# Graph network with GIN, gated, convolution and edge-feature passes over edges

A Trainium2 kernel in raw Bass, and a series of changes to it. Each change is traced through the code, then its result is given.

Eight passes walk 1563 rows of 128 edges each. In every pass `gather` on the Pool engine fetches rows by indirect DMA into the 300-row ring `RINGF`, in 157 batches of at most ten whose completions count on two semaphores, one for even and one for odd batches. In the first seven passes the sync engine turns those counts into `batch_in` and hands ring space back through `ring_free`; the tensor engine multiplies the rows with one-hot matrices and the vector engine adds the products into per-node sums, while `positions` interleaves the dense stages two blocks at a time. In the last pass Pool raises `batch_in` itself, `join` on the vector engine reads the ring, and `e_joined` frees it. All order between engines comes from explicit semaphore waits.

## The inputs

The reference program's inputs, by name, type and shape:

~~~text
x: float32 [12500, 64]
src: int32 [200000]
dst: int32 [200000]
edge_type_4: int32 [200000]
edge_weight: float32 [200000]
L0_gnn_W1: float32 [64, 64]
L0_gnn_b1: float32 [64]
L0_gnn_W2: float32 [64, 64]
L0_gnn_b2: float32 [64]
L1_gnn_W: float32 [4, 64, 64]
L1_gnn_b: float32 [4, 64]
L1_gnn_w_ih: float32 [192, 64]
L1_gnn_w_hh: float32 [192, 64]
L1_gnn_b_ih: float32 [192]
L1_gnn_b_hh: float32 [192]
L2_gnn_W1: float32 [64, 64]
L2_gnn_b1: float32 [64]
L2_gnn_W2: float32 [64, 64]
L2_gnn_b2: float32 [64]
L3_gnn_W: float32 [64, 128]
L3_gnn_b: float32 [64]
L3_gnn_gamma: float32 [64]
L3_gnn_beta: float32 [64]
~~~

## The kernel

This version passes the check below. Parts that the changes do not touch are left out, as marked.

~~~python
import math
from contextlib import ExitStack
import concourse.bass as bass
from concourse import mybir
F32 = mybir.dt.float32
I32 = mybir.dt.int32
BF16 = mybir.dt.bfloat16
ALU = mybir.AluOpType
ACT = mybir.ActivationFunctionType
AX_X = mybir.AxisListType.X
P = 128
N = 12500
E = 200000
D = 64
TYPES = 4
STEPS = 4
SLOPE = 0.3
EPS = 1e-5
CH = 2
NB = -(-N // P)
NBX = NB + 2 * CH
NCH = NB // CH
ROWS = -(-E // P)
VISITS = ROWS - 1 + NB
VT = -(-VISITS // P)
GRP = 10
HALF = GRP // 2
PITCH = D + 1
BANK = 512
GROUPS = VISITS // GRP
SPAN = GROUPS // 2
SLOTS = SPAN + NCH
RING = 30
RING_ROWS = RING * GRP
BATCHES = -(-ROWS // GRP)
ODD_BATCHES = BATCHES // 2
IN_ROWS = [ROWS - ODD_BATCHES * GRP, ODD_BATCHES * GRP]
REACH = (GRP - 1 + NB - 1) // GRP + 1
BY_GRP = (6554, 16)
BY_SPAN = (3277, 16)
BY_RING = (874, 18)
GIN, GATED, MIXED, CONV, LAST, EDGE = 0, (1, 2, 3), 4, 5, 6, 7
WRITES_SUMS = {GIN: 0, 1: 0, 2: 0, 3: 0, MIXED: 4, CONV: 1}
SUMS_AT = [1]
for _n in range(EDGE):
    SUMS_AT.append(SUMS_AT[-1] + GROUPS + (SLOTS if _n in WRITES_SUMS else 0))
STAT_CH = 14
STAT = -(-GROUPS // STAT_CH) * STAT_CH
QUADS = -(-GRP // 4)
LPG = 4 * QUADS
CHUNK_AT, FREE_AT, LAST_AT, APART_AT = 256, 512, 768, 800
LOADS = 21
S_MEAN, S_VAR, S_ROOT, S_SCALE, S_MIDST, S_TMP, S_SIGN = range(7)
HOLD = 4
TINY = 1e-20
PIECES = [(0, 42), (42, 74), (74, 92), (92, 98)]
FAR = 1 << 20
# ... lines 58 to 64 left out
def gnn_kernel(nc, x, dst_rows, src_cols, type_cols, row_ends, batch_ends, L0_W1, L0_b1, L0_W2, L0_b2, L1_Wt, L1_b,
               L1_wih, L1_whh, L1_bih, L1_bhh, L2_W1, L2_b1, L2_W2, L2_b2, L3_Wt, L3_b, L3_gamma, L3_beta, out):
    def dram(name, shape, dt):
        return nc.dram_tensor(name, shape, dt).ap()
# ... lines 69 to 78 left out
    with ExitStack() as ctx:
        def sb(name, shape, dt=F32):
            return ctx.enter_context(nc.sbuf_tensor(name, shape, dt))
        def sem(name):
            return ctx.enter_context(nc.semaphore(name))
        def sems(*names):
            return [sem(n) for n in names]
        def cut(t, at, shape):
            names = "abcd"[:len(shape)]
            lens = dict(zip(names[1:], shape[1:]))
            return t[:, at:at + math.prod(shape)].rearrange(f"p ({' '.join(names)}) -> p {' '.join(names)}", **lens)
        ps = ctx.enter_context(nc.psum_tensor("ps", [P, 8 * BANK], F32))
        RINGF = sb("RINGF", [P, RING_ROWS * PITCH])
        A = sb("A", [P, NBX * P])
        DLOC = sb("DLOC", [P, VT * P])
        IDX = sb("IDX", [P, VT * P], I32)
        IDX4 = sb("IDX4", [P, VT * P], I32)
        LISTS = sb("LISTS", [P, GROUPS * LPG], I32)
        OH = sb("OH", [P, 2, GRP, P])
        TEMP = sb("TEMP", [P, 4736])
        ZERO = sb("ZERO", [1, BANK], BF16)
        CNT = sb("CNT", [P, NBX])
        DINV = sb("DINV", [P, NBX])
        SA = sb("SA", [P, NBX])
        SB = sb("SB", [P, NBX])
        IDENT = sb("IDENT", [P, P])
        IOTAR = sb("IOTAR", [P, P])
        VIS = sb("VIS", [P, VT])
        BND = sb("BND", [P, NB])
        ENDS = sb("ENDS", [P, VT], I32)
        ENDF = sb("ENDF", [P, VT])
        CNTB = sb("CNTB", [P, NB])
        TS = sb("TS", [P, NB])
        IOB = sb("IOB", [P, NB])
        BJ = sb("BJ", [P, VT])
        BJ128 = sb("BJ128", [P, VT])
        TJF = sb("TJF", [P, VT])
        TJ = sb("TJ", [P, VT], I32)
        BT = sb("BT", [VT, P], I32)
        WHEN = sb("WHEN", [P, 2, NCH], I32)
        TWICE = sb("TWICE", [P, NCH])
        TURN = sb("TURN", [P, NCH], I32)
        HITS = sb("HITS", [P, 2, NCH])
        DUE = sb("DUE", [P, 2])
        LASTROW = sb("LASTROW", [P, BATCHES], I32)
        ONES = sb("ONES", [P, P])
        NONE = sb("NONE", [P, CH, D])
        XS = sb("XS", [P, 2, CH, D])
        XIN = sb("XIN", [P, 2, CH, D])
        EPSC = sb("EPSC", [P, 1])
        WG = sb("WG", [P, 4 * D])
        BG = sb("BG", [1, 2, 4 * D])
        BG3 = sb("BG3", [PITCH, CH * 4 * D], BF16)
        ONE16 = sb("ONE16", [PITCH, P], BF16)
        WT = sb("WT", [PITCH, TYPES * D])
# ... lines 134 to 139 left out
        BC = sb("BC", [P, 5, D])
        ST = sb("ST", [P, 7, D])
        Af = A[:, :]
        A3 = Af.rearrange("p (b f) -> p b f", f=P)
        SUMS, FEAT = A3[:, 0:NB, 0:D], A3[:, 0:NB, D:P]
# ... lines 145 to 147 left out
        FIRST, CHUNK, FREE, LASTS, APART = (MORE[:, at:at + n] for at, n in (
            (0, GROUPS), (CHUNK_AT, SLOTS), (FREE_AT, BATCHES), (LAST_AT, 2), (APART_AT, SLOTS // 2)))
        PICK = cut(TEMP, 0, [2, CH, P])
        XG = cut(TEMP, 512, [2, CH * P])
        XT = cut(TEMP[0:PITCH, :], 1024, [2, CH * P])
        R1 = cut(TEMP[0:PITCH, :], 1536, [2, CH * P])
        RZ = cut(TEMP, 2048, [2, CH, P])
        NN = cut(TEMP, 2560, [2, CH, D])
        NEXT = cut(TEMP, 2816, [2, CH, D])
        DZ = cut(TEMP, 3072, [CH, D])
        CEN = cut(TEMP, 3200, [2, CH, D])
        SQ = cut(TEMP, 3456, [CH, D])
        TW = cut(TEMP, 3584, [2, CH * TYPES * D])
        LN = cut(TEMP, 4608, [2, 4, CH])
        OHf = OH[:, :, :, :].rearrange("p a u e -> p (a u e)")
        BELOW = cut(TEMP, 0, [NB, VT])
        EB = OHf[:, 0:VT * P].bitcast(I32).rearrange("p (g e) -> p g e", g=VT)
        DL16 = OHf[:, VT * P:VT * P + VT * P // 2].bitcast(BF16).rearrange("p (g e) -> p g e", g=VT)
        DVIS = cut(TEMP, 0, [VT, P])
        LOW = RINGF[:, NB * D:NB * D + VT * P].bitcast(I32)
        BLK = TEMP[0:1, 0:VT * P].bitcast(I32)
        VROW = TEMP[0:1, VT * P:VT * P + VISITS].bitcast(I32).rearrange("a (g u) -> a g u", u=GRP)
        KTMP = OHf[0:1, 0:VISITS].bitcast(I32).rearrange("a (g u) -> a g u", u=GRP)
        MASK = IDX4[:, :].bitcast(F32)
        AT = SLOT1
        OTS = cut(TEMP, 0, [2, GRP, P])
        DROW = TEMP[:, 2 * GRP * P:3 * GRP * P].bitcast(BF16).rearrange("p (h u e) -> p h u e", h=2, u=GRP)
        TOTALS = cut(TEMP, 3 * GRP * P, [2, P])
        JOINED, SQUARED = (OHf[:, k * 2 * GRP * D:(k + 1) * 2 * GRP * D].rearrange(
            "p (h u f) -> p h u f", h=2, u=GRP) for k in range(2))
        LOADED, ACTED, REST = (cut(RINGF, k * HOLD * GRP * D, [HOLD, GRP, D]) for k in range(3))
        MOVED = cut(RINGF, 14 * GRP * D + NB * D, [2, GRP, D])
# ... lines 180 to 183 left out
        SHORT = TEMP[:, 1536:1536 + GRP * P].bitcast(BF16).rearrange("p (h u e) -> p h u e", h=2, u=GRP)
        OH16 = OHf.bitcast(BF16).rearrange("p (k u e) -> p k u e", k=HOLD, u=GRP)
        def bank(k):
            return ps[:, k * BANK:(k + 1) * BANK]
# ... lines 188 to 201 left out
        ps_mid = bank(6)[:, 0:D]
        ends_in, x_in, w_in, typ_in, more_in = sems("ends_in", "x_in", "w_in", "typ_in", "more_in")
        iota_done, vnum_set, dve_done, below, totals, rows_known, rows_in = sems(
            "iota_done", "vnum_set", "dve_done", "below", "totals", "rows_known", "rows_in")
        cols_done, turned, tabled, blk_out, blk_in, loc_set, dloc_cast, dloc_out, due_set, due_turned = sems(
            "cols_done", "turned", "tabled", "blk_out", "blk_in", "loc_set", "dloc_cast", "dloc_out", "due_set",
            "due_turned")
        centred, squared, varred, rooted, normed, idx_set, table_out = sems(
            "centred", "squared", "varred", "rooted", "normed", "idx_set", "table_out")
        pool_go = sem("pool_go")
        weights_set, root_deg, more_clear, at_in = sems("weights_set", "root_deg", "more_clear", "at_in")
        rows_gated = sems("rows_gated0", "rows_gated1")
        rows_other = sems("rows_other0", "rows_other1")
        onehot = sems("onehot0", "onehot1")
        batch_in, ring_free, product, sums, table_ready = sems(
            "batch_in", "ring_free", "product", "sums", "table_ready")
        s_picked, s_turned, s_copied, s_gated = sems("s_picked", "s_turned", "s_copied", "s_gated")
        s_relu, s_hidden, s_sig, s_pre, s_tanh, s_mix = sems(
            "s_relu", "s_hidden", "s_sig", "s_pre", "s_tanh", "s_mix")
        s_xs, s_sum, s_cen, s_sq, s_root, s_rstd, s_feat = sems(
            "s_xs", "s_sum", "s_cen", "s_sq", "s_root", "s_rstd", "s_feat")
        s_turned2, s_copied2, s_made, s_typed, s_conv = sems(
# ... lines 224 to 232 left out
        e_turned, e_picked, e_joined, e_squared, e_counted = (
            sem(f"e_{n}") for n in ("turned", "picked", "joined", "squared", "counted"))
        e_moved, e_acted, e_rest, e_low, e_product, e_added = (
            sem(f"e_{n}") for n in ("moved", "acted", "rest", "low", "product", "added"))
        e_zeroed, e_weighed = sems("e_zeroed", "e_weighed")
        result, stored = sems("result", "stored")
        block = ctx.enter_context(nc.Block())
        def rows_of(n):
            return (rows_gated, n - 1) if 1 <= n <= STEPS else (rows_other, max(0, n - STEPS))
        def positions(eng, span, *stages):
            for p in range(SLOTS + max(lag for lag, _ in stages)):
                if p < SPAN:
                    span(p)
                for lag, stage in stages:
                    if 0 <= p - lag < SLOTS:
                        stage(p - lag, (p - lag) % 2, (p - lag) // 2, p >= SPAN)
        def groups_in_fours(body):
            def of(eng):
                for g in range(GROUPS):
                    body(g, g % 2, g % HOLD, g // 2, g // HOLD)
            return of
        def later(v, least=1):
            return not isinstance(v, int) or v >= least
        def group_cols(t, g):
            return t[:, bass.ds(g * GRP, GRP)]
        def chunk_of(t, c):
            return t[:, bass.ds(c, CH), :]
        def by_block(table, width):
            return table.rearrange("(p b t) f -> p b (t f)", p=P, b=NBX, t=width // D)
        @block.sync
        def _(sp):
# ... lines 264 to 292 left out
            for n in range(EDGE):
                rows, turn = rows_of(n)
                def come(h, count):
                    sp.wait_ge(rows[h], turn * (16 * IN_ROWS[h]) + count * 16)
                    sp.sem_inc(batch_in, 1)
                def free(b):
                    groups = sp.value_load(FREE[:, bass.ds(b - RING, 1)], min_val=1, max_val=GROUPS)
                    sp.wait_ge(product, n * GROUPS + groups)
                    sp.sem_inc(ring_free, 1)
                for i in range(0, RING // 2 - 1):
                    for h in range(2):
                        come(h, i * GRP + GRP)
                for i in range(RING // 2 - 1, ODD_BATCHES - 1):
                    for h in range(2):
                        come(h, i * GRP + GRP)
                        free(2 * i + h + 2)
                come(0, ODD_BATCHES * GRP)
                free(BATCHES - 1)
                come(1, IN_ROWS[1])
                come(0, IN_ROWS[0])
                for h in range(2):
                    count = sp.value_load(LASTS[:, h:h + 1], min_val=16, max_val=8 * SLOTS)
# ... lines 315 to 320 left out
            def load_row(g, h):
                sp.dma_start(DROW[:, h, :, :].rearrange("p u e -> p (u e)"),
                             dloc_dram[bass.ds(g * GRP, GRP), :].rearrange("u e -> (u e)").partition_broadcast(P)
                             ).then_inc(drow_in[h], 16)
            def keep(g, h):
                sp.wait_ge(e_joined, g + 1)
                sp.dma_start(kept[:, bass.ds(g * GRP, GRP), :], JOINED[:, h, :, :]).then_inc(kept_out[h], 16)
            def load_and_keep(g, h):
                sp.wait_ge(e_turned, g - 1)
                load_row(g, h)
                keep(g - 2, h)
            for h in range(2):
                sp.wait_ge(sent[h], EDGE * (8 * SLOTS))
            for h in range(2):
                load_row(h, h)
# ... lines 336 to 340 left out
            def load_back(g, k):
                sp.dma_start(LOADED[:, k, :, :], kept[:, bass.ds(g * GRP, GRP), :]).then_inc(kept_in[k], 16)
            def load_group(g, h, k, i, q):
                if later(g, HOLD):
                    sp.wait_ge(e_moved, g - HOLD + 1)
                    load_back(g, k)
            for g in range(HOLD):
                sp.wait_ge(kept_out[g % 2], (g // 2 + 1) * 16)
                load_back(g, g)
            for h in range(2):
                sp.wait_ge(kept_out[h], SPAN * 16)
            for h in range(2):
                sp.wait_ge(x_out[h], SLOTS * 16)
# ... lines 354 to 360 left out
        def _(pool):
# ... lines 362 to 369 left out
            nc.gpsimd.iota(LASTROW[:, :], [[GRP, BATCHES]], base=GRP - 1, channel_multiplier=0).then_inc(vnum_set, 1)
            pool.wait_ge(rows_known, 1)
            for g in range(VT):
                nc.gpsimd.indirect_dma_start(
                    out=EB[:, g, :], out_offset=None, in_=dst_rows,
                    in_offset=bass.IndirectOffsetOnAxis(ap=TJ[:, g:g + 1], axis=0)).then_inc(rows_in, 16)
            def gather(n, table, index, pitch):
                rows, turn = rows_of(n)
                for b in range(BATCHES):
                    h = b % 2
                    if b >= 1:
                        pool.wait_ge(rows[1 - h], turn * (16 * IN_ROWS[1 - h]) + ((b + 1) // 2) * (16 * GRP))
                        pool.sem_inc(batch_in if n == EDGE else pool_go, 1)
                    if b >= RING and n < EDGE:
                        pool.wait_ge(ring_free, n * (BATCHES - RING) + b - RING + 1)
                        pool.sem_inc(pool_go, 1)
                    elif b >= RING:
                        pool.wait_ge(e_joined, min(b - RING + REACH, GROUPS))
                        pool.sem_inc(pool_go, 1)
                    for k in range(b * GRP, min((b + 1) * GRP, ROWS)):
                        at = (k % RING_ROWS) * pitch
                        nc.gpsimd.indirect_dma_start(
                            out=RINGF[:, at:at + D], out_offset=None, in_=table,
                            in_offset=bass.IndirectOffsetOnAxis(ap=index[:, k:k + 1], axis=0)
                        ).then_inc(rows[h], 16)
                if n == EDGE:
                    pool.wait_ge(rows[0], (turn + 1) * (16 * IN_ROWS[0]))
                    pool.sem_inc(batch_in, 1)
            pool.wait_ge(idx_set, 1)
            pool.wait_ge(table_out, 16)
            gather(GIN, tab_gin, IDX, PITCH)
            for n in (*GATED, MIXED):
                pool.wait_ge(table_ready, 2 * n)
                gather(n, tab_gated[n % 2], IDX4, D)
            pool.wait_ge(table_ready, 2 * CONV)
            gather(CONV, tab_gcn[0], IDX, D)
            pool.wait_ge(table_ready, 2 * LAST)
            gather(LAST, tab_gcn[1], IDX, D)
            pool.wait_ge(table_ready, 2 * EDGE)
            gather(EDGE, tab_edge, IDX, D)
            def low(g, k):
                pool.wait_ge(e_rest, g + 1)
                nc.gpsimd.tensor_tensor(LOW16[:, k, :, :], REST[:, k, :, :], MID16[:, k, :, :], ALU.subtract
                                        ).then_inc(e_low, 1)
            def split(g, h, k, i, q):
                pool.wait_ge(e_acted, g + 1)
                nc.gpsimd.tensor_tensor(REST[:, k, :, :], ACTED[:, k, :, :], HIGH16[:, k, :, :], ALU.subtract
                                        ).then_inc(e_rest, 1)
# ... lines 418 to 422 left out
        def _(act):
# ... lines 424 to 436 left out
            def no_groups(p):
                pass
            def copied(n, rows):
                def stage(s, odd, i, tail):
                    act.wait_ge(s_turned, n * SLOTS + s + 1)
                    if later(s, 2) or n:
                        act.wait_ge(s_gated, n * SLOTS + s - 1)
                    nc.scalar.copy(XG[0:rows, odd, :], ps_t[0:rows, :]).then_inc(s_copied, 1)
                return stage
            def copied2(n, func):
                def stage(s, odd, i, tail):
                    act.wait_ge(s_turned2, n * SLOTS + s + 1)
                    if later(s, 2) or n:
                        act.wait_ge(s_made, n * SLOTS + s - 1)
                    nc.scalar.activation(XT[0:D, odd, :], ps_t2[0:D, :], func).then_inc(s_copied2, 1)
                return stage
            def hidden(s, odd, i, tail):
# ... lines 454 to 456 left out
                nc.scalar.activation(R1[0:D, odd, :], ps_hid[odd], ACT.Relu, bias=B01[:, 0:1]).then_inc(s_relu, 1)
            def spread(turn):
                def stage(s, odd, i, tail):
                    act.wait_ge(s_cen, turn * SLOTS + s + 1)
                    for k in range(CH):
                        nc.scalar.activation(SQ[:, k, :], CEN[:, odd, k, :], ACT.Square, scale=0.125,
                                             accum_out=LN[:, odd, 1, k:k + 1]).then_inc(s_sq, 1)
                return stage
            def root(turn):
                def stage(s, odd, i, tail):
                    act.wait_ge(s_sq, (turn * SLOTS + s + 1) * CH)
                    nc.scalar.activation(LN[:, odd, 2, :], LN[:, odd, 1, :], ACT.Sqrt, bias=EPSC[:, 0:1]).then_inc(s_root, 1)
                return stage
            def gates(n):
                def stage(s, odd, i, tail):
                    act.wait_ge(s_gated, n * SLOTS + s + 1)
                    nc.scalar.activation(RZ[:, odd, :, :], ps_gate[odd][:, :, 0:2 * D], ACT.Sigmoid).then_inc(s_sig, 1)
                return stage
            def bent(n):
                def stage(s, odd, i, tail):
                    act.wait_ge(s_pre, ((n - 1) * SLOTS + s) * 2 + 2)
                    nc.scalar.activation(ps_gate[odd][:, :, 0:D], NN[:, odd, :, :], ACT.Tanh).then_inc(s_tanh, 1)
                return stage
            def fetch(s, odd, i, tail):
# ... lines 481 to 483 left out
                nc.scalar.dma_start(XIN[:, odd, :, :], chunk_of(x_gin, c)).then_inc(x_come[odd], 16)
            def store(table, turn):
                def stage(s, odd, i, tail):
                    c = act.value_load(CHUNK[:, bass.ds(s, 1)], min_val=0, max_val=NB + CH)
                    act.wait_ge(s_xs, turn * SLOTS + s + 1)
                    nc.scalar.dma_start(chunk_of(table, c), XS[:, odd, :, :]).then_inc(x_out[odd], 16)
                return stage
            def send(n, table, width, done, turn):
                def stage(s, odd, i, tail):
                    c = act.value_load(CHUNK[:, bass.ds(s, 1)], min_val=0, max_val=NB + CH)
                    act.wait_ge(done, turn * SLOTS + s + 1)
                    nc.scalar.dma_start(chunk_of(by_block(table, width), c),
                                        TW[:, odd, 0:CH * width].rearrange("p (c f) -> p c f", c=CH)
                                        ).then_inc(sent[odd], 16)
                return stage
            def typed(n):
                def stage(s, odd, i, tail):
                    act.wait_ge(s_made, n * SLOTS + s + 1)
                    if later(s, 2) or n:
                        act.wait_ge(sent[odd], n * (8 * SLOTS) + i * 16)
                    nc.scalar.copy(TW[:, odd, :], bank(7)).then_inc(s_typed, 1)
# ... lines 505 to 518 left out
            def shorten(p):
                for h in range(2):
                    g = 2 * p + h
                    act.wait_ge(onehot[h], CONV * SPAN + p + 1)
                    if later(p, 1):
                        act.wait_ge(short_out[h], p * 16)
# ... lines 525 to 531 left out
            def square(g, h):
                act.wait_ge(e_joined, g + 1)
                nc.scalar.activation(SQUARED[:, h, :, :], JOINED[:, h, :, :], ACT.Square).then_inc(e_squared, 1)
# ... lines 535 to 539 left out
            def load_short(g, k):
                nc.scalar.dma_start(OH16[:, k, :, :], shorts[:, bass.ds(g * GRP, GRP), :]).then_inc(short_in[k], 16)
            act.wait_ge(e_counted, GROUPS)
            for h in range(2):
                act.wait_ge(kept_out[h], SPAN * 16)
            for g in range(HOLD):
                load_short(g, g)
# ... lines 547 to 549 left out
            def weigh(b):
                nc.scalar.activation(A3[:, bass.ds(b, 1), D:P], ST[:, S_SCALE:S_SCALE + 1, :], ACT.Copy,
                                     scale=CNT[:, bass.ds(b, 1)]).then_inc(e_weighed, 1)
# ... lines 553 to 566 left out
        def _(pe):
            pe.wait_ge(below, 1)
            nc.tensor.matmul(ps[:, 0:NB], ONES[:, :], CNTB[:, :], start=True, stop=True).then_inc(totals, 1)
            pe.wait_ge(due_set, 1)
            for k in range(2):
# ... lines 572 to 587 left out
            def zero(base):
                for k in range(2):
                    nc.tensor.matmul(ps[:, base + k * BANK:base + k * BANK + HALF * PITCH], ZERO[:, 0:P],
                                     ZERO[:, 0:HALF * PITCH], start=True, stop=True)
            def accumulate(base, place, width, onehots_, rows_):
                return nc.tensor.matmul(ps[:, base:][:, bass.ds(place, width)], onehots_, rows_, start=False,
                                        stop=False, skip_group_check=True)
            def products(n, width, slots, pitch):
                def group(p, h):
# ... lines 597 to 599 left out
                    needed = pe.value_load(LOC[:, bass.ds(g * LPG + GRP, 1)], min_val=1, max_val=BATCHES)
                    pe.wait_ge(onehot[h], n * SPAN + p + 1)
                    zero(base)
                    pe.wait_ge(batch_in, n * BATCHES + needed)
                    for u in range(GRP):
                        ins = accumulate(base, at[u], width, OH[:, h, u, :], RINGF[:, bass.ds(rows[u], width)])
                    ins.then_inc(product, 1)
                def span(p):
                    for h in range(2):
                        group(p, h)
                return span
            def turn(n, width, lag):
                def stage(s, odd, i, tail):
                    pe.wait_ge(s_picked, n * SLOTS + s + 1)
                    if later(s) or n:
                        pe.wait_ge(s_copied, n * SLOTS + s)
                    if later(s, lag + 1) or n:
                        pe.wait_ge(s_copied2, n * SLOTS + (max(0, s - lag) if isinstance(s, int) else s - lag))
                    for k in range(CH):
                        ins = nc.tensor.transpose(ps_t[0:width, k * P:(k + 1) * P], PICK[:, odd, k, 0:width],
                                                  IDENT[:, :])
                    ins.then_inc(s_turned, 1)
                return stage
            def turn2(n, lag=None):
                def stage(s, odd, i, tail):
                    pe.wait_ge(s_feat, n * SLOTS + s + 1)
                    if later(s) or n:
                        pe.wait_ge(s_copied2, n * SLOTS + s)
                    if lag is not None:
                        turns = min(s + lag + 1, SLOTS) if isinstance(s, int) else s + lag + 1
                        pe.wait_ge(s_copied, n * SLOTS + turns)
                    for k in range(CH):
                        ins = nc.tensor.transpose(ps_t2[0:D, k * P:(k + 1) * P], NEXT[:, odd, k, :], IDENT[:, :])
                    ins.then_inc(s_turned2, 1)
                return stage
            def hidden(s, odd, i, tail):
                pe.wait_ge(s_copied, s + 1)
                if later(s, 2):
                    pe.wait_ge(s_xs, s - 1)
                nc.tensor.matmul(ps_hid[odd], W01[:, :], XG[0:D, odd, :], start=True, stop=True).then_inc(s_gated, 1)
            def mlp_out(s, odd, i, tail):
                pe.wait_ge(s_relu, s + 1)
                for k in range(CH):
                    ins = nc.tensor.matmul(ps_x[odd][:, k, :], R1[:, odd, k * P:(k + 1) * P], W02[:, :], start=True,
                                           stop=True)
                ins.then_inc(s_hidden, 1)
            def gates(n):
                def stage(s, odd, i, tail):
                    pe.wait_ge(s_copied, n * SLOTS + s + 1)
                    if n == MIXED and later(s, 2):
                        pe.wait_ge(s_xs, SLOTS + s - 1)
                    else:
                        pe.wait_ge(s_feat, n * SLOTS if n == MIXED else n * SLOTS + s - 1)
                    nc.tensor.matmul(bank(5 + odd), ONE16[:, :], BG3[:, :], start=True, stop=True)
                    for k in range(CH):
                        ins = nc.tensor.matmul(ps_gate[odd][:, k, :], XG[:, odd, k * P:(k + 1) * P], WG[:, :],
                                               start=False, stop=False, skip_group_check=True)
                    ins.then_inc(s_gated, 1)
                return stage
            def make(n, out_, rows, weights, done, turn_):
                def stage(s, odd, i, tail):
                    pe.wait_ge(s_copied2, n * SLOTS + s + 1)
                    if later(s) or turn_:
                        pe.wait_ge(done, turn_ * SLOTS + s)
                    for k in range(CH):
                        ins = nc.tensor.matmul(out_[:, k, :], XT[0:rows, odd, k * P:(k + 1) * P], weights,
                                               start=True, stop=True)
                    ins.then_inc(s_made, 1)
                return stage
            pe.wait_ge(tabled, 2)
            pe.wait_ge(loc_set, 1)
            pe.wait_ge(w_in, 16 * LOADS)
            pe.wait_ge(weights_set, 1)
            positions(pe, products(GIN, PITCH, SLOT1, PITCH), (2, mlp_out), (1, hidden), (0, turn(GIN, D, 3)),
                      (4, make(GIN, ps_type, PITCH, WT[:, :], s_typed, GIN)), (3, turn2(GIN, 3)))
            for n in GATED:
# ... lines 676 to 688 left out
            def pick_u(g, h):
                at = load_many(AT, g, (NB - 1) * P)
                pe.wait_ge(e_turned, g + 1)
                if later(g, 2):
                    pe.wait_ge(e_joined, g - 1)
                for u in range(GRP):
                    ins = nc.tensor.matmul(ps_u[:, h, u // HALF, u % HALF, :], OTS[:, h, u, :],
                                           Af[:, D:][:, bass.ds(at[u], D)], start=True, stop=True)
                ins.then_inc(e_picked, 1)
            def total_group(g, h):
                if not isinstance(g, int) or g < GROUPS - 1:
                    pick_u(g + 1, 1 - h)
                pe.wait_ge(e_squared, g + 1)
                for w, table in enumerate((JOINED, SQUARED)):
                    for u in range(0, GRP, 2):
                        ins = nc.tensor.matmul(ps_stat[w][:, bass.ds(2 * g, 2)],
                                               table[:, h, u:u + 2, :].rearrange("p u f -> p (u f)"),
                                               MASK[:, bass.ds(g * GRP + u, 2)], start=False, stop=False,
                                               skip_group_check=True)
                ins.then_inc(e_counted, 1)
            pick_u(0, 0)
            total_group(0, 0)
            for i in range(0, SPAN - 1):
                total_group(2 * i + 1, 1)
                total_group(2 * i + 2, 0)
            total_group(GROUPS - 1, 1)
            pe.wait_ge(stat_wide, 1)
            for w in range(2):
                for u in range(2):
# ... lines 718 to 733 left out
        def _(dve):
            count = [0]
            def link(ins):
                count[0] += 1
                ins.then_inc(dve_done, 1)
                dve.wait_ge(dve_done, count[0])
            V = nc.vector
# ... lines 741 to 767 left out
            def over_f(t):
                return t[:, 0:NB].unsqueeze(2).broadcast_to([P, NB, D])
# ... lines 770 to 782 left out
            link(V.reciprocal(SB[:, 0:NB], SB[:, 0:NB]))
            V.scalar_tensor_tensor(SUMS, H, 0.0, over_f(SB), ALU.max, ALU.mult).then_inc(normed, 1)
            dve.wait_ge(rows_in, 16 * VT)
            for g in range(VT):
# ... lines 787 to 888 left out
            def summed(n, p, tail):
                return SUMS_AT[n] + (GROUPS if tail else 2 * p + 2) + written_before(n, p)
            def sum_edges(n):
                def span(p):
                    for h in range(2):
                        g = 2 * p + h
                        into, counts = window(g)
                        dve.wait_ge(product, n * GROUPS + g + 1)
                        dve.wait_ge(sums, summed(n, p, False) - 2 + h)
                        ins = V.tensor_tensor(into, into, ps_g[:, h, :, :, 0:D], ALU.add)
                        if n == GIN:
                            ins = V.tensor_tensor(counts, counts, ps_g[:, h, :, :, D], ALU.add)
                        ins.then_inc(sums, 1)
                        if not isinstance(p, int) or p < SPAN - 1:
                            if n == CONV:
                                dve.wait_ge(short_set, g + 1)
                            onehots(g + 2, h).then_inc(onehot[h], 1)
                if n == LAST:
                    dve.wait_ge(short_set, GROUPS)
                for h in range(2):
                    onehots(h, h).then_inc(onehot[h], 1)
                return span
            def chunk(s):
                return dve.value_load(CHUNK[:, bass.ds(s, 1)], min_val=0, max_val=NB + CH)
            def sums_of(c):
                return chunk_of(A3, c)[:, :, 0:D]
            def feat_of(c):
                return chunk_of(A3, c)[:, :, D:P]
            def pick(n, clear):
                def stage(s, odd, i, tail):
                    c = chunk(s)
                    if later(s, 2) or n:
                        dve.wait_ge(s_turned, n * SLOTS + s - 1)
                    dve.wait_ge(sums, summed(n, s, tail))
                    width = D if n == GIN else P
                    V.tensor_copy(PICK[:, odd, :, 0:width], chunk_of(A3, c)[:, :, 0:width]).then_inc(s_picked, 1)
                    if clear:
                        dve.wait_ge(s_picked, n * SLOTS + s + 1)
                        V.tensor_copy(sums_of(c), NONE[:, :, :]).then_inc(sums, 1)
                return stage
            def centre(turn, s, odd):
                at = turn * SLOTS + s
                dve.wait_ge(s_xs, at + 1)
                V.tensor_reduce(LN[:, odd, 0, :], XS[:, odd, :, :], AX_X, ALU.add).then_inc(s_sum, 1)
                dve.wait_ge(s_sum, at + 1)
                V.scalar_tensor_tensor(CEN[:, odd, :, :], LN[:, odd, 0, :].unsqueeze(2).broadcast_to([P, CH, D]),
                                       -1.0 / D, XS[:, odd, :, :], ALU.mult, ALU.add).then_inc(s_cen, 1)
            def scaled(n, turn, feat):
                def stage(s, odd, i, tail):
                    into = feat_of(chunk(s)) if feat else None
                    dve.wait_ge(s_root, turn * SLOTS + s + 1)
                    V.reciprocal(LN[:, odd, 3, :], LN[:, odd, 2, :]).then_inc(s_rstd, 1)
                    dve.wait_ge(s_rstd, turn * SLOTS + s + 1)
                    by = LN[:, odd, 3, :].unsqueeze(2).broadcast_to([P, CH, D])
                    if feat:
                        V.scalar_tensor_tensor(into, CEN[:, odd, :, :], 0.0, by, ALU.max, ALU.mult)
                    if later(s, 2) or n:
                        dve.wait_ge(s_turned2, n * SLOTS + s - 1)
                    V.scalar_tensor_tensor(NEXT[:, odd, :, :], CEN[:, odd, :, :], 0.0, by, ALU.max, ALU.mult
                                           ).then_inc(s_feat, 1)
                return stage
            def after_mlp(s, odd, i, tail):
                held = feat_of(chunk(s))
                dve.wait_ge(s_hidden, s + 1)
                if later(s, 2):
                    dve.wait_ge(x_out[odd], i * 16)
                V.scalar_tensor_tensor(XS[:, odd, :, :], ps_x[odd], 0.0, held, ALU.max, ALU.add).then_inc(s_xs, 1)
                centre(0, s, odd)
            def pre(n):
                def stage(s, odd, i, tail):
                    at = ((n - 1) * SLOTS + s) * 2
                    dve.wait_ge(s_sig, (n - 1) * SLOTS + s + 1)
                    V.tensor_tensor(NN[:, odd, :, :], RZ[:, odd, :, 0:D], ps_gate[odd][:, :, 3 * D:4 * D], ALU.mult
                                    ).then_inc(s_pre, 1)
                    dve.wait_ge(s_pre, at + 1)
                    V.tensor_tensor(NN[:, odd, :, :], NN[:, odd, :, :], ps_gate[odd][:, :, 2 * D:3 * D], ALU.add
                                    ).then_inc(s_pre, 1)
# ... lines 966 to 974 left out
                def stage(s, odd, i, tail):
                    feat = feat_of(chunk(s))
                    mixed(n, s, odd, feat, ((n - 1) * SLOTS + s) * 2)
                    V.tensor_tensor(feat, DZ, ps_gate[odd][:, :, 0:D], ALU.add)
                    dve.wait_ge(s_turned2, n * SLOTS + s - 1)
                    V.tensor_tensor(NEXT[:, odd, :, :], DZ, ps_gate[odd][:, :, 0:D], ALU.add).then_inc(s_feat, 1)
                return stage
            def mix_last(s, odd, i, tail):
# ... lines 983 to 990 left out
                V.tensor_copy(feat, XS[:, odd, :, :])
            def convolved(n, turn, lag):
                def stage(s, odd, i, tail):
                    c = chunk(s)
                    by = DINV[:, bass.ds(c, CH)].unsqueeze(2).broadcast_to([P, CH, D])
                    dve.wait_ge(s_made, n * SLOTS + s + 1)
                    dve.wait_ge(sent[odd], n * (8 * SLOTS) + i * 16)
                    dve.wait_ge(sums, SUMS_AT[n] + (GROUPS if tail else 2 * (s + lag) + 2) + s)
                    V.tensor_tensor(sums_of(c), ps_conv, by, ALU.mult).then_inc(sums, 1)
                    V.tensor_tensor(TW[:, odd, 0:CH * D].rearrange("p (c f) -> p c f", c=CH), ps_conv, by, ALU.mult
                                    ).then_inc(s_conv, 1)
                return stage
            def normal(c, to, k, ins_at):
                for b in range(CH):
                    ins = V.scalar_tensor_tensor(to[:, b:b + 1, :], A3[:, bass.ds(c + b, 1), 0:D],
                                                 DINV[:, bass.ds(c + b, 1)], ps_b[k].unsqueeze(1), ALU.mult, ALU.add)
                ins.then_inc(ins_at, 1)
# ... lines 1008 to 1010 left out
                dve.wait_ge(s_turned2, CONV * SLOTS + s - 1)
                normal(c, NEXT[:, odd, :, :], 0, s_feat)
            def last_in(s, odd, i, tail):
                c = chunk(s)
                at = (STEPS - 1) * SLOTS * 2 + SLOTS * 3 + s
                dve.wait_ge(sums, summed(LAST, s, tail))
                dve.wait_ge(s_feat, LAST * SLOTS + s - 1)
                normal(c, CEN[:, odd, :, :], 1, s_mix)
                dve.wait_ge(s_mix, at + 1)
                dve.wait_ge(x_out[odd], SLOTS // 2 * 16 + i * 16)
                V.tensor_tensor(XS[:, odd, :, :], feat_of(c), CEN[:, odd, :, :], ALU.add).then_inc(s_xs, 1)
                centre(2, s, odd)
            def edge_out(s, odd, i, tail):
                c = chunk(s)
                dve.wait_ge(s_made, LAST * SLOTS + s + 1)
                dve.wait_ge(sent[odd], LAST * (8 * SLOTS) + i * 16)
                V.tensor_copy(TW[:, odd, 0:CH * D].rearrange("p (c f) -> p c f", c=CH), ps_vu[:, :, 0:D])
                V.tensor_copy(feat_of(c), ps_vu[:, :, D:P]).then_inc(s_conv, 1)
            positions(dve, sum_edges(GIN), (0, pick(GIN, True)), (3, scaled(GIN, 0, True)), (2, after_mlp))
            for n in GATED:
                dve.wait_ge(s_feat, n * SLOTS)
                positions(dve, sum_edges(n), (0, pick(n, True)), (2, mix(n)), (1, pre(n)))
            dve.wait_ge(s_feat, MIXED * SLOTS)
            dve.wait_ge(root_deg, 1)
            link(V.reciprocal(DINV[:, :], SB[:, :]))
            positions(dve, sum_edges(MIXED), (3, scaled(MIXED, 1, False)), (0, pick(MIXED, False)), (2, mix_last),
                      (1, pre(MIXED)), (4, convolved(MIXED, 0, 4)))
            for k in range(2):
                link(V.tensor_copy(ps_b[k], BC[:, k, :]))
            positions(dve, sum_edges(CONV), (0, conv_in), (1, convolved(CONV, 1, 1)))
            positions(dve, sum_edges(LAST), (1, scaled(LAST, 2, False)), (0, last_in), (2, edge_out))
            dve.wait_ge(s_conv, 3 * SLOTS)
            for h in range(2):
                dve.wait_ge(short_out[h], SPAN * 16)
            V.tensor_copy(ps_lane, VIS[:, 0:1])
            link(V.tensor_scalar(MASK, DLOC[:, :], 0.0, None, ALU.is_ge))
            V.scalar_tensor_tensor(MASK, DLOC[:, :], P - 0.5, MASK, ALU.is_lt, ALU.mult).then_inc(mask_set, 1)
            link(V.tensor_scalar(CNT[:, :], CNT[:, :], 1.0, None, ALU.max))
            link(V.reciprocal(CNT[:, :], CNT[:, :]))
            V.memset(SUMS, 0.0).then_inc(e_added, 1)
# ... lines 1051 to 1056 left out
            def load_rows(g):
                rows = []
                for q in range(QUADS):
                    _, regs = nc.values_load_multi_w_load_instructions(
                        SLOT[:, bass.ds(g * LPG + 4 * q, 4)], engines=[mybir.EngineType.DVE], min_val=0,
                        max_val=(RING_ROWS - 1) * D, skip_runtime_bounds_check_because="rows of the ring")
                    rows += list(regs)
                return rows[:GRP]
            def join(g, h, i):
                rows = load_rows(g)
                needed = dve.value_load(LOC[:, bass.ds(g * LPG + GRP, 1)], min_val=1, max_val=BATCHES)
                dve.wait_ge(e_picked, g + 1)
                if later(g, 2):
                    dve.wait_ge(kept_out[h], i * 16)
                    dve.wait_ge(e_counted, g - 1)
                dve.wait_ge(batch_in, EDGE * BATCHES + needed)
                for u in range(GRP):
                    ins = V.tensor_tensor(JOINED[:, h, u, :], RINGF[:, bass.ds(rows[u], D)],
                                          ps_u[:, h, u // HALF, u % HALF, :], ALU.add)
                ins.then_inc(e_joined, 1)
            turned_onehots(0, 0, 0)
            turned_onehots(1, 1, 0)
            join(0, 0, 0)
            for i in range(1, SPAN):
                turned_onehots(2 * i, 0, i)
                join(2 * i - 1, 1, i - 1)
# ... lines 1083 to 1103 left out
            link(V.tensor_tensor(ST[:, S_VAR, :], ST[:, S_VAR, :], ST[:, S_TMP, :], ALU.subtract))
            V.tensor_scalar(ST[:, S_VAR, :], ST[:, S_VAR, :], 0.0, None, ALU.max).then_inc(stat_var, 1)
            link(V.tensor_tensor(ST[:, S_MEAN, :], ST[:, S_MEAN, :], bias, ALU.add))
            dve.wait_ge(stat_root, 1)
# ... lines 1108 to 1115 left out
            for h in range(2):
                dve.wait_ge(kept_out[h], SPAN * 16)
            def edge_add(g, h):
                into, _ = window(g)
# ... lines 1120 to 1123 left out
            def sum_step(g, h, k, i, q):
# ... lines 1125 to 1130 left out
                if real:
                    dve.wait_ge(e_moved, g + 1)
                    V.scalar_tensor_tensor(ACTED[:, k, :, :], MOVED[:, h, :, :], SLOPE, MOVED[:, h, :, :], ALU.mult,
                                           ALU.max).then_inc(e_acted, 1)
            groups_in_fours(sum_step)(dve)
            for g in range(GROUPS, GROUPS + 2):
# ... lines 1137 to 1146 left out
def kernel(**inputs):
# ... lines 1148 to 1174 left out
    args = {k: nc.dram_tensor(k, v.shape, mybir.dt.from_np(v.dtype), kind="ExternalInput").ap()
            for k, v in arrays.items()}
    out = nc.dram_tensor("out", (P, NB, D), F32, kind="ExternalOutput").ap()
# ... lines 1178 to 1181 left out
~~~

## The check

Each version is built for the chip and then run in the instruction-level simulator with its race detector on. The run must end, and the outputs must be finite and agree with the reference within bounds. A version can fail by a data race (a PSUM bank conflict among them), a semaphore race, a deadlock, NaN or inf, wrong values, a read of memory that it has not written, or a refusal by the build. The simulator fills memory that was never written with NaN and refuses most reads of bytes that still belong to an earlier tile.

## Change 1, to the kernel above

~~~diff
--- before.py
+++ after.py
@@ -377,9 +377,6 @@
                 rows, turn = rows_of(n)
                 for b in range(BATCHES):
                     h = b % 2
-                    if b >= 1:
-                        pool.wait_ge(rows[1 - h], turn * (16 * IN_ROWS[1 - h]) + ((b + 1) // 2) * (16 * GRP))
-                        pool.sem_inc(batch_in if n == EDGE else pool_go, 1)
                     if b >= RING and n < EDGE:
                         pool.wait_ge(ring_free, n * (BATCHES - RING) + b - RING + 1)
                         pool.sem_inc(pool_go, 1)
@@ -388,6 +385,9 @@
                         pool.sem_inc(pool_go, 1)
                     for k in range(b * GRP, min((b + 1) * GRP, ROWS)):
                         at = (k % RING_ROWS) * pitch
+                        if b >= 1 and k % GRP == 1:
+                            pool.wait_ge(rows[1 - h], turn * (16 * IN_ROWS[1 - h]) + ((b + 1) // 2) * (16 * GRP))
+                            pool.sem_inc(batch_in if n == EDGE else pool_go, 1)
                         nc.gpsimd.indirect_dma_start(
                             out=RINGF[:, at:at + D], out_offset=None, in_=table,
                             in_offset=bass.IndirectOffsetOnAxis(ap=index[:, k:k + 1], axis=0)
~~~

The change moves the Pool engine's wait for batch `b - 1`, with its `pool_go` or `batch_in` increment, from ahead of batch `b` to between that batch's first and second rows. Two things are to be checked: whether each count awaited on `rows[1 - h]` can be reached only by rows of completed batches, and whether `batch_in` in the `EDGE` pass still rises once per batch without a circular wait through `e_joined`.

With the wait at `k % GRP == 1`, one row of batch `b`, counted on `rows[h]`, may be in flight beside batch `b - 1`, counted on `rows[1 - h]`. The awaited `((b + 1) // 2) * (16 * GRP)` is 160 for each batch of that parity through `b - 1`, which is every increment issued on that semaphore in the pass so far. Batch `b` shares its semaphore with `b - 2`, and `b - 2` was awaited in full before the second row of `b - 1`. A later batch can therefore fill neither Pool's counts nor those of `come`.

In the `EDGE` pass `b` runs from 1 to 156, and each batch has such a row; batch 156 holds rows 1560 to 1562. That makes 156 increments, and the closing wait for 783 rows adds the 157th.

At the `e_joined` wait of batch `b`, b - 1 batches are counted and groups through b - 20 are awaited. `VISITS = ROWS - 1 + NB` only adds visits to rows, so visit v reads row v or an earlier one, and those groups need at most b - 19 batches. No circle closes.

Verdict: it passes the check.

Result: the version passed the check.

## Change 2, to the kernel above

~~~diff
--- before.py
+++ after.py
@@ -375,11 +375,13 @@
                     in_offset=bass.IndirectOffsetOnAxis(ap=TJ[:, g:g + 1], axis=0)).then_inc(rows_in, 16)
             def gather(n, table, index, pitch):
                 rows, turn = rows_of(n)
+                def landed(b, but=0):
+                    pool.wait_ge(rows[b % 2], turn * (16 * IN_ROWS[b % 2]) + (b // 2 + 1) * (16 * GRP) - 16 * but)
                 for b in range(BATCHES):
                     h = b % 2
-                    if b >= 1:
-                        pool.wait_ge(rows[1 - h], turn * (16 * IN_ROWS[1 - h]) + ((b + 1) // 2) * (16 * GRP))
-                        pool.sem_inc(batch_in if n == EDGE else pool_go, 1)
+                    if b >= 2 and b % 2 == 0:
+                        landed(b - 1)
+                        pool.sem_inc(pool_go, 1)
                     if b >= RING and n < EDGE:
                         pool.wait_ge(ring_free, n * (BATCHES - RING) + b - RING + 1)
                         pool.sem_inc(pool_go, 1)
@@ -388,6 +390,9 @@
                         pool.sem_inc(pool_go, 1)
                     for k in range(b * GRP, min((b + 1) * GRP, ROWS)):
                         at = (k % RING_ROWS) * pitch
+                        if n == EDGE and b >= 1 and k % GRP == 2:
+                            landed(b - 1)
+                            pool.sem_inc(batch_in, 1)
                         nc.gpsimd.indirect_dma_start(
                             out=RINGF[:, at:at + D], out_offset=None, in_=table,
                             in_offset=bass.IndirectOffsetOnAxis(ap=index[:, k:k + 1], axis=0)
~~~

The change makes `gather` wait for the preceding batch only ahead of even batches, and in the `EDGE` pass also before each later batch's third row, where `batch_in` is incremented. Two things are to be checked: whether `batch_in` in the `EDGE` pass rises once per batch, the short last one included, and whether every count that `come` awaits on `rows[0]` implies that the named even batch has landed.

In the `EDGE` pass the increment stands at `k % GRP == 2` for `b` from 1 to 156. Batch 156 holds rows 1560, 1561 and 1562, so it has a third row as well. Those 156 increments, each behind `landed(b - 1)`, and the one after the closing wait make 157. At the `e_joined` wait of batch `b` the count is b - 1, while groups through b - 20 need at most b - 19 batches, so Pool and `join` cannot block each other.

In the earlier passes Pool awaits only odd batches: batch 2i + 2 starts after `rows[1]` holds 160(i + 1). `come` wants 160(i + 1) on `rows[0]` for batch 2i. Pool's gathers are software-generated, and the Trainium skill's DMA page says that all 16 engines then post an increment, as a strongly ordered write that lands after every earlier write of that engine.

Batch 2i was queued before batch 2i + 1. A full odd count thus means that every engine has already posted its share of batch 2i. `rows[0]` stands at 160(i + 1) before batch 2i + 2 can add to it.

Verdict: it passes the check.

Result: the version passed the check.

## Change 3, to the kernel above

This one passes the check and is taken as given; a later change starts from it.

~~~diff
--- before.py
+++ after.py
@@ -30,6 +30,7 @@
 GROUPS = VISITS // GRP
 SPAN = GROUPS // 2
 SLOTS = SPAN + NCH
+PEEL = 6
 RING = 30
 RING_ROWS = RING * GRP
 BATCHES = -(-ROWS // GRP)
@@ -208,7 +209,7 @@
             "due_turned")
         centred, squared, varred, rooted, normed, idx_set, table_out = sems(
             "centred", "squared", "varred", "rooted", "normed", "idx_set", "table_out")
-        pool_go = sem("pool_go")
+        pool_go, pe_go, dve_go, act_go = sems("pool_go", "pe_go", "dve_go", "act_go")
         weights_set, root_deg, more_clear, at_in = sems("weights_set", "root_deg", "more_clear", "at_in")
         rows_gated = sems("rows_gated0", "rows_gated1")
         rows_other = sems("rows_other0", "rows_other1")
@@ -240,15 +241,44 @@
         def rows_of(n):
             return (rows_gated, n - 1) if 1 <= n <= STEPS else (rows_other, max(0, n - STEPS))
         def positions(eng, span, *stages):
-            for p in range(SLOTS + max(lag for lag, _ in stages)):
-                if p < SPAN:
-                    span(p)
+            def stages_at(p, i, r, tail):
                 for lag, stage in stages:
-                    if 0 <= p - lag < SLOTS:
-                        stage(p - lag, (p - lag) % 2, (p - lag) // 2, p >= SPAN)
+                    odd = (r - lag) % 2
+                    if isinstance(p, int):
+                        if 0 <= p - lag < SLOTS:
+                            stage(p - lag, odd, (p - lag) // 2, tail)
+                    else:
+                        stage(p - lag, odd, i + (r - lag - odd) // 2, tail)
+            for p in range(PEEL):
+                span(p)
+                stages_at(p, p // 2, p % 2, False)
+            with eng.Fori(PEEL // 2, SPAN // 2) as i:
+                for r in range(2):
+                    span(2 * i + r)
+                    stages_at(2 * i + r, i, r, False)
+            span(SPAN - 1)
+            stages_at(SPAN - 1, SPAN // 2, 0, False)
+            stages_at(SPAN, SPAN // 2, 1, True)
+            with eng.Fori(SPAN // 2 + 1, SLOTS // 2) as i:
+                for r in range(2):
+                    stages_at(2 * i + r, i, r, True)
+            for p in range(SLOTS, SLOTS + max(lag for lag, _ in stages)):
+                stages_at(p, p // 2, p % 2, True)
+        def groups_apart(eng, body):
+            for h in range(2):
+                body(h, h, 0)
+            with eng.Fori(1, SPAN) as i:
+                for h in range(2):
+                    body(2 * i + h, h, i)
         def groups_in_fours(body):
             def of(eng):
-                for g in range(GROUPS):
+                for g in range(6):
+                    body(g, g % 2, g % HOLD, g // 2, g // HOLD)
+                with eng.Fori(0, (GROUPS - 6) // HOLD - 1) as j:
+                    for r in range(HOLD):
+                        body(HOLD * j + 6 + r, r % 2, (6 + r) % HOLD, 2 * j + 3 + r // 2,
+                             j + (6 + r) // HOLD)
+                for g in range(GROUPS - HOLD, GROUPS):
                     body(g, g % 2, g % HOLD, g // 2, g // HOLD)
             return of
         def later(v, least=1):
@@ -299,10 +329,10 @@
                     groups = sp.value_load(FREE[:, bass.ds(b - RING, 1)], min_val=1, max_val=GROUPS)
                     sp.wait_ge(product, n * GROUPS + groups)
                     sp.sem_inc(ring_free, 1)
-                for i in range(0, RING // 2 - 1):
+                with sp.Fori(0, RING // 2 - 1) as i:
                     for h in range(2):
                         come(h, i * GRP + GRP)
-                for i in range(RING // 2 - 1, ODD_BATCHES - 1):
+                with sp.Fori(RING // 2 - 1, ODD_BATCHES - 1) as i:
                     for h in range(2):
                         come(h, i * GRP + GRP)
                         free(2 * i + h + 2)
~~~

## Change 4, on top of change 2

~~~diff
--- before.py
+++ after.py
@@ -390,9 +390,6 @@
                         pool.sem_inc(pool_go, 1)
                     for k in range(b * GRP, min((b + 1) * GRP, ROWS)):
                         at = (k % RING_ROWS) * pitch
-                        if n == EDGE and b >= 1 and k % GRP == 2:
-                            landed(b - 1)
-                            pool.sem_inc(batch_in, 1)
                         nc.gpsimd.indirect_dma_start(
                             out=RINGF[:, at:at + D], out_offset=None, in_=table,
                             in_offset=bass.IndirectOffsetOnAxis(ap=index[:, k:k + 1], axis=0)
~~~

The change removes from `gather` the `EDGE` pass's wait before each batch's third row and the `batch_in` increment that followed it. Two things are to be checked: whether `batch_in` still reaches every count `EDGE * BATCHES + needed` that `join` awaits, and whether the remaining `landed` waits keep each count on `rows[0]` tied to the even batch it stands for.

The seven passes in `for n in range(EDGE)` leave `batch_in` at 7 * 157 = 1099. In the `EDGE` pass the sync engine adds nothing, and with the third-row increment gone Pool adds to `batch_in` only once, after the whole batch loop.

`join(0, 0, 0)` awaits `EDGE * BATCHES + needed` with `needed` at least 1, so it needs at least 1100. Pool issues batches 0 to 29 and then, at b = 30, awaits `e_joined` at min(30 - 30 + 11, 166) = 11. `e_joined` rises only in `join` and is still 0. `join` waits for Pool's closing increment, that increment waits for the loop to end, and the loop waits for eleven joins: the circle is closed. `keep` and `square` stand at `e_joined` 1, and `total_group(0, 0)` stands at `e_squared` behind them.

The remaining `landed` waits are sound. A full odd count means every engine has posted the earlier even batch, by the ordered increments that the Trainium skill's DMA page describes. They raise only `pool_go`, so the run cannot end.

Verdict: it deadlocks.

Result: the version deadlocked.

~~~text
DeadlockException: Deadlock detected!
simulate(): machine quiescent with 52 timeline(s) still parked — deadlock:
  core 0 I-13775: parked on SemWait { wait: SyncWait { sync_type: semaphore, id: 197, ant_name: Some("e_joined"), wait_mode: sem_ge_imm, wait_value: Some(1), wait_reg: None }, receive_overhead_ns: 0 }
  core 0 I-299734: parked on DeviceAcquire { device: Engine { engine: PE, component: WAIT_STAGE }, role: OTHER, parts: DeviceParts { mask: 65535, mode: 0 } }
  core 0 I-299734: parked on SemWait { wait: SyncWait { sync_type: semaphore, id: 198, ant_name: Some("e_squared"), wait_mode: sem_ge_imm, wait_value: Some(1), wait_reg: None }, receive_overhead_ns: 29 }
  core 0 I-299735: parked on DeviceAcquire { device: Engine { engine: PE, component: WAIT_STAGE }, role: OTHER, parts: DeviceParts { mask: 65535, mode: 0 } }
[cut]
~~~

## Change 5, on top of change 3

~~~diff
--- before.py
+++ after.py
@@ -676,10 +676,12 @@
             def gates(n):
                 def stage(s, odd, i, tail):
                     pe.wait_ge(s_copied, n * SLOTS + s + 1)
+                    pe.sem_inc(pe_go, 1)
                     if n == MIXED and later(s, 2):
                         pe.wait_ge(s_xs, SLOTS + s - 1)
                     else:
                         pe.wait_ge(s_feat, n * SLOTS if n == MIXED else n * SLOTS + s - 1)
+                    pe.sem_inc(pe_go, 1)
                     nc.tensor.matmul(bank(5 + odd), ONE16[:, :], BG3[:, :], start=True, stop=True)
                     for k in range(CH):
                         ins = nc.tensor.matmul(ps_gate[odd][:, k, :], XG[:, odd, k * P:(k + 1) * P], WG[:, :],
@@ -689,8 +691,10 @@
             def make(n, out_, rows, weights, done, turn_):
                 def stage(s, odd, i, tail):
                     pe.wait_ge(s_copied2, n * SLOTS + s + 1)
+                    pe.sem_inc(pe_go, 1)
                     if later(s) or turn_:
                         pe.wait_ge(done, turn_ * SLOTS + s)
+                        pe.sem_inc(pe_go, 1)
                     for k in range(CH):
                         ins = nc.tensor.matmul(out_[:, k, :], XT[0:rows, odd, k * P:(k + 1) * P], weights,
                                                start=True, stop=True)
@@ -738,7 +742,7 @@
                 ins.then_inc(e_counted, 1)
             pick_u(0, 0)
             total_group(0, 0)
-            for i in range(0, SPAN - 1):
+            with pe.Fori(0, SPAN - 1) as i:
                 total_group(2 * i + 1, 1)
                 total_group(2 * i + 2, 0)
             total_group(GROUPS - 1, 1)
@@ -1044,15 +1048,19 @@
                 c = chunk(s)
                 at = (STEPS - 1) * SLOTS * 2 + SLOTS * 3 + s
                 dve.wait_ge(sums, summed(LAST, s, tail))
+                dve.sem_inc(dve_go, 1)
                 dve.wait_ge(s_feat, LAST * SLOTS + s - 1)
+                dve.sem_inc(dve_go, 1)
                 normal(c, CEN[:, odd, :, :], 1, s_mix)
                 dve.wait_ge(s_mix, at + 1)
+                dve.sem_inc(dve_go, 1)
                 dve.wait_ge(x_out[odd], SLOTS // 2 * 16 + i * 16)
                 V.tensor_tensor(XS[:, odd, :, :], feat_of(c), CEN[:, odd, :, :], ALU.add).then_inc(s_xs, 1)
                 centre(2, s, odd)
             def edge_out(s, odd, i, tail):
                 c = chunk(s)
                 dve.wait_ge(s_made, LAST * SLOTS + s + 1)
+                dve.sem_inc(dve_go, 1)
                 dve.wait_ge(sent[odd], LAST * (8 * SLOTS) + i * 16)
                 V.tensor_copy(TW[:, odd, 0:CH * D].rearrange("p (c f) -> p c f", c=CH), ps_vu[:, :, 0:D])
                 V.tensor_copy(feat_of(c), ps_vu[:, :, D:P]).then_inc(s_conv, 1)
@@ -1071,6 +1079,7 @@
             positions(dve, sum_edges(LAST), (1, scaled(LAST, 2, False)), (0, last_in), (2, edge_out))
             dve.wait_ge(s_conv, 3 * SLOTS)
             for h in range(2):
+                dve.sem_inc(dve_go, 1)
                 dve.wait_ge(short_out[h], SPAN * 16)
             V.tensor_copy(ps_lane, VIS[:, 0:1])
             link(V.tensor_scalar(MASK, DLOC[:, :], 0.0, None, ALU.is_ge))
@@ -1096,9 +1105,12 @@
                 rows = load_rows(g)
                 needed = dve.value_load(LOC[:, bass.ds(g * LPG + GRP, 1)], min_val=1, max_val=BATCHES)
                 dve.wait_ge(e_picked, g + 1)
+                dve.sem_inc(dve_go, 1)
                 if later(g, 2):
                     dve.wait_ge(kept_out[h], i * 16)
+                    dve.sem_inc(dve_go, 1)
                     dve.wait_ge(e_counted, g - 1)
+                    dve.sem_inc(dve_go, 1)
                 dve.wait_ge(batch_in, EDGE * BATCHES + needed)
                 for u in range(GRP):
                     ins = V.tensor_tensor(JOINED[:, h, u, :], RINGF[:, bass.ds(rows[u], D)],
~~~

The change puts `pe_go` and `dve_go` increments after many waits on the tensor and vector engines, and rolls the `total_group` loop into `pe.Fori`. Two things are to be checked: whether every wait, with or without an increment after it, builds and still precedes the instruction it guards, and whether `total_group` and its look-ahead `pick_u` keep the right groups and counts at both loop ends.

In `gates` the stream is now the wait on `s_copied`, an increment, the wait on `s_feat` or `s_xs`, an increment, and then the matmul of `BG3`. `make`, `last_in`, `edge_out` and `join` alternate in the same way, and the waits on `x_out[odd]`, `sent[odd]` and `batch_in` keep their places directly before vector instructions. In the `short_out` loop the increment precedes each wait. `gather` already relies on this form: a `ring_free` wait, a `pool_go` increment, then a DMA that overwrites the ring. An increment stands behind its wait in the engine's own program, so nothing after it passes an unmet count. The only semaphores that the diff adds increments to are `pe_go` and `dve_go`, which no printed line awaits, so no awaited count shifts.

`pe.Fori(0, SPAN - 1)` gives i = 0 to 81, hence groups 1 to 164 with parities 1 and 0. Each looks ahead to groups 2 to 165, where `later(g, 2)` is true in either form. `total_group(0, 0)` outside the loop picks group 1 without an `e_joined` wait. `total_group(GROUPS - 1, 1)` has an integer 165, fails `g < GROUPS - 1`, and picks nothing beyond the end.

Verdict: it passes the check.

Result: the version passed the check.

## Change 6, on top of change 1

~~~diff
--- before.py
+++ after.py
@@ -375,8 +375,13 @@
                     in_offset=bass.IndirectOffsetOnAxis(ap=TJ[:, g:g + 1], axis=0)).then_inc(rows_in, 16)
             def gather(n, table, index, pitch):
                 rows, turn = rows_of(n)
+                def landed(b, but=0):
+                    pool.wait_ge(rows[b % 2], turn * (16 * IN_ROWS[b % 2]) + (b // 2 + 1) * (16 * GRP) - 16 * but)
                 for b in range(BATCHES):
                     h = b % 2
+                    if b >= 2 and b % 2 == 0:
+                        landed(b - 1)
+                        pool.sem_inc(pool_go, 1)
                     if b >= RING and n < EDGE:
                         pool.wait_ge(ring_free, n * (BATCHES - RING) + b - RING + 1)
                         pool.sem_inc(pool_go, 1)
~~~

The change adds a helper `landed` and, ahead of every even batch from the second on, a full wait for the preceding odd batch with a `pool_go` increment, keeping the wait before the second row. Two things are to be checked: whether each count on `rows` is reached only by the batches it names, and whether the earlier wait can always be met before `ring_free` or `e_joined` is awaited.

For an even `b`, `landed(b - 1)` awaits `rows[1]` at (b / 2) * 160 above the pass's base. Odd batches through `b - 1` are exactly what Pool has issued on that semaphore, so the count needs all of them. The wait kept at `k % GRP == 1` repeats this count for even `b`, and for odd `b` it awaits `rows[0]` through `b - 1`, again everything issued there. A batch's first row follows the full wait for `b - 2`, placed before the second row of `b - 1` or earlier. Each count thus belongs to the batches it names, for `come` as well.

When the new wait is reached, all ten gathers of `b - 1` are already issued, past their own `ring_free` or `e_joined`. They complete without any further step by another engine, so the wait is met before this batch's `ring_free` or `e_joined` is asked for.

In the `EDGE` pass `batch_in` rises only at the second row and at the close, 156 + 1 = 157 times. At the `e_joined` wait it has b - 1 batches, against at most b - 19 needed by groups through b - 20, since visit v reads row v or an earlier one.

Verdict: it passes the check.

Result: the version passed the check.
